# A change to a kernel

A Trainium2 kernel in raw Bass. Each change is traced through the code before it is run; then its result is given, and at the end why.

## The inputs

From the reference program:

~~~python
kernel_name = 'mk_vit_tower_postln_d2_tok_img768_r4_66b065'
~~~

The reference program's inputs, by name, type and shape:

~~~text
x: float32 [32, 3, 84, 84]
L0_tok_conv_w: float32 [192, 3, 16, 16]
L0_tok_conv_b: float32 [192]
L0_tok_pos_table: float32 [1024, 192]
L0_attn_Wq: float32 [192, 48]
L0_attn_Wkv: float32 [192, 384]
L0_attn_Wproj: float32 [192, 192]
L0_attn_bproj: float32 [192]
L0_ffn_Wg: float32 [192, 8]
L0_ffn_W1: float32 [8, 192, 768]
L0_ffn_b1: float32 [8, 768]
L0_ffn_W2: float32 [8, 768, 192]
L0_ffn_b2: float32 [8, 192]
L1_attn_Wq: float32 [192, 384]
L1_attn_Wk: float32 [192, 384]
L1_attn_Wv: float32 [192, 192]
L1_attn_lambda_p: float32 [12, 1, 1]
L1_attn_Wo: float32 [192, 192]
L1_attn_bo: float32 [192]
L1_ffn_Wg: float32 [8, 192]
L1_ffn_bg: float32 [8]
L1_ffn_Wqkv: float32 [576, 192]
L1_ffn_bqkv: float32 [576]
L1_ffn_Wproj: float32 [192, 192]
L1_ffn_bproj: float32 [192]
L1_ffn_A: float32 [8, 16, 192]
L1_ffn_ba: float32 [8, 16]
L1_ffn_Bm: float32 [8, 576, 16]
L1_ffn_bb: float32 [8, 576]
~~~

## The kernel

This version passes the check below. Parts that the changes do not touch are left out, as marked.

~~~python
from contextlib import ExitStack
import concourse.bass as bass
from concourse import mybir
F32 = mybir.dt.float32
F32R = mybir.dt.float32r
BF16 = mybir.dt.bfloat16
I32 = mybir.dt.int32
ALU = mybir.AluOpType
ACT = mybir.ActivationFunctionType
AX = mybir.AxisListType
B, CIN, IMG, PATCH = 32, 3, 84, 16
SIDE = 32
NB = IMG // PATCH
N = NB * NB
T = B * N
C = 192
CA, CB = 128, C - 128
KP = CIN * PATCH * PATCH
KCH = KP // 128
# ... lines 20 to 22 left out
IG = 4
# ... lines 24 to 31 left out
NBLK = (TOPK * T - E) // 128 + E
# ... lines 33 to 46 left out
HQ = 4
# ... lines 48 to 53 left out
CONSTS = [("ident", 128), ("mask1", HQ), ("iota8", E), ("wp0ta", 256), ("wp0tb", 256), ("resa", RES_A), ("resb", RES_B)]
MOEC = [("tri", 128), ("every", 128), ("iota128", 128), ("ids", 3 * PICKS), ("thr", THR), ("before", (E + 1) * E), ("over", E),
# ... lines 56 to 59 left out
W1A = [("wq1", 2 * C), ("wk1", 2 * C), ("wv1", C), ("wo1", C), ("lam", H1), ("wa2", 128), ("wg2", E),
# ... lines 61 to 64 left out
def view(ap, dims):
    return bass.AP(tensor=ap.tensor, offset=ap.offset, ap=[list(ap.ap[0])] + [list(d) for d in dims])
def build(nc, io):
    with ExitStack() as ctx:
        def sb(name, shape, dt=F32, scope=ctx):
            return scope.enter_context(nc.sbuf_tensor(name, shape, dt))
        def sem(name):
            return ctx.enter_context(nc.semaphore(name))
        ps = ctx.enter_context(nc.psum_tensor("ps", [128, 8, 512], F32))
# ... lines 74 to 89 left out
        thresholds, before, over_base = (col(moec, MOEC, n) for n in ("thr", "before", "over"))
# ... lines 91 to 100 left out
        lam_raw = col(w1a, W1A, "lam")
# ... lines 102 to 106 left out
        lam_exp = sb("lam_exp", [128, H1])
        lam = sb("lam", [128, 2, 3, HQ])
# ... lines 109 to 123 left out
        s0 = view(h_tok[:, 0, 0:1], [[16 * D0, 2], [D0, 16], [1, D0]])
        e0 = view(x_tok[:, 0, 0:1], [[16 * D0, 2], [D0, 16], [1, D0]])
# ... lines 126 to 138 left out
        p1 = sb("p1", [128, 2, 3, HQ, 32], scope=late)
# ... lines 140 to 150 left out
        st1 = sb("st1", [128, 2, 4, 24], scope=late)
# ... lines 152 to 158 left out
        with ExitStack() as first:
            pat = sb("pat", [128, KCH, C + T], scope=first)
            pos_t = sb("pos_t", [128, 2, N + 1], scope=first)
            pos = sb("pos", [128, 2, N], scope=first)
            wkv_hi = sb("wkv_hi", [128, 2, KV], F32R, scope=first)
            wkv_lo = sb("wkv_lo", [128, 2, KV], F32R, scope=first)
            warm = sb("warm", [128, 128], scope=first)
            minus_mean = sb("minus_mean", [128, 128], scope=first)
            x0_hi = sb("x0_hi", [CA, 32 * B], F32R, scope=first)
            x0_lo = sb("x0_lo", [CA, 32 * B], F32R, scope=first)
            x0_tail = sb("x0_tail", [128, 32 * B], F32R, scope=first)
# ... lines 170 to 198 left out
        k_bd = sb("k_bd", [128, 3, HQ, T])
# ... lines 200 to 231 left out
        kv_act, kv_dve = sem("kv_act"), sem("kv_dve")
        q0_ready = sem("q0_ready")
        q0_act, q0_dve = sem("q0_act"), sem("q0_dve")
        s0_ready, s0_act, s0_dve = sem("s0_ready"), sem("s0_act"), sem("s0_dve")
        s0_shifted, s0_exp = sem("s0_shifted"), sem("s0_exp")
        inv_ready, a0_ready, a0_last = sem("inv_ready"), sem("a0_ready"), sem("a0_last")
        a0T_ready, a0T_done = sem("a0T_ready"), sem("a0T_done")
        o0_ready, o0_act, o0_dve = sem("o0_ready"), sem("o0_act"), sem("o0_dve")
        proj_ready = sem("proj_ready")
        summed = sem("summed")
        centred, wp_gated, wp_gates = sem("centred"), sem("wp_gated"), sem("wp_gates")
        centre_ready, shift_back_ready = sem("centre_ready"), sem("shift_back_ready")
        veps_ready, rstd_ready = sem("veps_ready"), sem("rstd_ready")
        x_ready = sem("x_ready")
        dve_chain = sem("dve_chain")
        x_cast, x_split, x_twice = sem("x_cast"), sem("x_split"), sem("x_twice")
        logits_ready, logits_read = sem("logits_ready"), sem("logits_read")
        shift_ready, gexp_ready, gates_ready = sem("shift_ready"), sem("gexp_ready"), sem("gates_ready")
        gT_ready = sem("gT_ready")
        gT_dve = sem("gT_dve")
        picks_ready, ranks_ready = sem("picks_ready"), sem("ranks_ready")
        onehot_ready, ids_ready = sem("onehot_ready"), sem("ids_ready")
        ranks_read, moved_ready = sem("ranks_read"), sem("moved_ready")
        from_ready, to_ready, expert_ready = sem("from_ready"), sem("to_ready"), sem("expert_ready")
        moec_cast = sem("moec_cast")
        xs_turned, xg_done = sem("xs_turned"), sem("xg_done")
        z_ready, hid_done = sem("z_ready"), sem("hid_done")
        y_ready, ys_done = sem("y_ready"), sem("ys_done")
        y2_half = sem("y2_half")
        wqk_cast, wqk_split = sem("wqk_cast"), sem("wqk_split")
# ... lines 262 to 268 stand in the diff
        o1_ready, o1_done = sem("o1_ready"), sem("o1_done")
        ha_done = sem("ha_done")
        hw_ready, hwT_ready, hw_done = sem("hw_ready"), sem("hwT_ready"), sem("hw_done")
        def wait(eng, s, value):
            if not isinstance(value, int) or value > 0:
                eng.wait_ge(s, value)
        TURN = {2: 0, 3: 1}
        RANK_BANK, IDS_BANK = 6, 7
        HOME, MOVED = slice(0, E), slice(E, NBLK)
        def ids_out(blks):
            return ps[:, IDS_BANK, 0:3 * E] if blks == HOME else ps[:, 4, 256:256 + 3 * NDYN]
        def one_hot_of(blks):
            n = blks.stop - blks.start
            return in_blk[:, PICKS * blks.start:PICKS * blks.stop].rearrange("p (i b) -> p i b", b=n)
        def ids_of(blks):
            n = blks.stop - blks.start
            return blk_ids[:, 3 * PICKS * blks.start:3 * PICKS * blks.stop].rearrange("p (i b v) -> p i b v", b=n, v=3)
        def sum_out(t):
            return ps[0:rows(t), 2 + t // 2, 256 * (t % 2):256 * (t % 2) + LW]
        def sum_of(t):
            return view(sum_out(t), [[RUN, 3], [1, CB]])
        def in_runs(x):
            return x.rearrange("p (r c) -> p r c", r=3)
        def spread(dst, src, j):
            whole = 512 // N
            cut = 512 - whole * N
            if j == 0:
                return [(view(dst[:, 0:1], [[32, whole], [1, N]]), view(src[:, 0:1], [[N, whole], [1, N]])),
                        (dst[:, 32 * whole:32 * whole + cut], src[:, whole * N:512])]
            rest = N - cut
            return [(dst[:, 32 * whole + cut:32 * whole + N], src[:, 0:rest]),
                    (view(dst[:, 32 * (whole + 1):32 * (whole + 1) + 1], [[32, B - whole - 1], [1, N]]),
                     view(src[:, rest:rest + 1], [[N, B - whole - 1], [1, N]]))]
        def dense(x):
            return x.rearrange("p (b n) -> p b n", n=N)
        def unpadded(x):
            return view(x[:, 0:1], [[32, B], [1, N]])
# ... lines 306 to 312 left out
        def images(x, n):
            return view(x[:, 32 * HALF_IMG * n:32 * HALF_IMG * n + 1], [[32, HALF_IMG], [1, N]])
# ... lines 315 to 320 left out
        XT_BANK, Y_BANK = [4, 5], [6, 7]
# ... lines 322 to 326 left out
        def queries_out(quad, n):
            par, a = quad // 2, quad % 2
            rr = slice(32 * quad, 32 * quad + 32)
            return (q0[rr, par, a, 8 * n:8 * n + 8, :],
                    view(ps[rr, 6 + n, N * par:N * par + 1], [[2 * N, 8], [1, N]]))
        def slotted(x, n):
            return view(x[:, 16 * B * n:16 * B * n + 1], [[32, B // 2], [1, N]])
        def dense_half(x, n):
            return view(x[:, HALF * n:HALF * n + 1], [[N, B // 2], [1, N]])
# ... lines 336 to 342 left out
        def reorder(h, half):
            pairs = []
            for rr in range(4):
# ... lines 346 to 350 left out
                pairs.append((view(dst, [[16 * N, 2], [2 * N, B // 4], [1, count]]),
                              view(src, [[512, 2], [2 * N, B // 4], [4, count]])))
            return pairs
        O0_BANK = [6, 0]
        def weighted0(r, gg):
            inv = st0[:, 2 + r % 2, :].rearrange("p (g a i) -> p g i a", i=IG, g=2)[:, gg]
            return (a0[:, r % 2, gg, :, :, 0:D0], e0[:, r % 2].rearrange("p (g a i) e -> p g i a e", i=IG, g=2)[:, gg],
                    bass.AP(tensor=inv.tensor, offset=inv.offset, ap=[list(d) for d in inv.ap] + [[0, D0]]))
# ... lines 359 to 408 left out
        def _(pool):
# ... lines 410 to 440 left out
            for r in range(3):
                pool.wait_ge(inv_ready, r + 1)
                wait(pool, a0T_ready, r - 1)
                for gg in range(2):
                    out, part, inv = weighted0(r, gg)
                    ins = pool.tensor_tensor(out, part, inv, ALU.mult)
                ins.then_inc(a0_ready, 1)
                pool.wait_ge(a0_ready, r + 1)
            def rsqrt(layer, pairs=range(PAIRS)):
                for pair in pairs:
# ... lines 451 to 454 left out
                    if layer == 0:
                        pool.tensor_tensor(shift_back[:, ts], neg_mean[:, ts], rstd[:, ts], ALU.mult).then_inc(shift_back_ready, 1)
# ... lines 457 to 481 left out
            for j in range(NBLK):
# ... lines 483 to 494 left out
                if j == 11:
                    fill(p1[:, :, :, :, N:32], 0.0, vbd_zero)
                    fill(lam[:, :, :, :], 1.0, vbd_zero)
                if j == 12:
                    fill(ob[CB:CB + 1, :], 1.0, vbd_zero)
                if j == 13:
                    fill(hwT[:, :], 0.0, vbd_zero)
                if j == 14:
                    fill(xpa[:, :], 0.0, vbd_zero)
                if j == 15:
                    fill(xpb[0:CB, :], 0.0, vbd_zero)
            pool.wait_ge(y_ready, NBLK)
            fill(qT[:, :, :, HALF:HALF + 8], 0.0, vbd_zero)
            fill(xt_lo[CB:128, :].bitcast(F32), 0.0, vbd_zero)
            rsqrt(1, range(2))
            def low_parts(n):
                pool.wait_ge(x_cast, 3 * n + 1)
                if n == 0:
                    pool.wait_ge(ch_act, 2)
                else:
                    pool.wait_ge(ch_dve, 2)
                pool.tensor_tensor(tokens(x_lo, n), images(xpa, n), tokens(x_hi, n).bitcast(F32), ALU.subtract).then_inc(x_split, 1)
                pool.wait_ge(x_cast, 3 * n + 2)
                pool.tensor_tensor(tokens(xt_lo[0:CB], n), images(xpb[0:CB], n), tokens(xt_hi[0:CB], n).bitcast(F32), ALU.subtract).then_inc(x_split, 1)
            def place_values(call, n, first, last):
                pool.wait_ge(v_flat, 4 * call + 2 * n + 2)
                if call:
                    pool.wait_ge(o1_ready, G)
                pool.wait_ge(x_split, 2 * n + 2)
                for k in range(first, last):
                    i, h = k // HQ, k % HQ
                    src = view(v_f[32 * i:32 * i + 32, 4 * n, 16 * h:16 * h + 1], [[C, 4], [64, 3], [1, 16]])
                    dst = view(v_bd[32 * h:32 * h + 32, 4 * n * IG + i, 0, 16 * h:16 * h + 1], [[IG * C, 4], [64, 3], [1, 16]])
# ... lines 528 to 539 stand in the diff
            place_values(0, 0, 0, 16)
            low_parts(1)
            add_sets(0)
            pool.wait_ge(qk_act, 5)
            for h in range(HQ):
                pool.tensor_tensor(k_bd[:, 0, h, HALF:2 * HALF], hwT[:, 0:HALF],
                                   view(head_mask1[:, h:h + 1], [[0, HALF]]), ALU.mult).then_inc(qk_pool, 1)
            add_sets(1)
            pool.wait_ge(p1_ready, 2)
            place_values(0, 1, 0, 4)
            add_sets(2)
            pool.wait_ge(p1_ready, 3)
            place_values(0, 1, 4, 7)
            add_sets(3)
            pool.wait_ge(p1_ready, 4)
            place_values(0, 1, 7, 16)
            for g in range(4, G):
                add_sets(g)
            rsqrt(2)
            place_values(1, 0, 0, 16)
            place_values(1, 1, 0, 16)
            rsqrt(3)
        PREP = 12
        PROJ_BANKS = [6, 7, 6, 7]
        def last_group(t):
            return (128 * t + rows(t) - 1) // GT
        @block.tensor
        def _(pe):
            def keep_busy(bank, n, width=128):
                for _ in range(n):
                    pe.matmul(ps[:, bank, 0:width], ident, w1a[:, 0:width] if width > 128 else ident, start=True, stop=True)
            def to_channels(layer, first, tiles):
                for t in tiles:
# ... lines 573 to 582 left out
                    pe.transpose(ps[:, first + t // 4, at:at + n], x_tok[0:n, t, 0:CA], ident[0:n, 0:n])
                    pe.transpose(ps[0:CB, first + 2 + t // 4, at:at + n], x_tok[0:n, t, CA:C], ident[0:n, 0:n]).then_inc(xT_ready, 1)
# ... lines 585 to 589 left out
            for k in range(KCH):
                hi, lo = pat_hi[:, k % 2, :], pat_lo[:, k % 2, :]
                first, final = k == 0, k == KCH - 1
                for n in range(2):
                    tok = slice(WC + HALF * n, WC + HALF * n + HALF)
                    pe.wait_ge(pat_high, 3 * k + n + 2)
                    pe.matmul(ps[:, n, 0:HALF], hi[:, 0:CA], hi[:, tok], start=first, stop=False)
                pe.wait_ge(pat_low, 4 * k + 2)
                for n in range(2):
                    tok = slice(WC + HALF * n, WC + HALF * n + HALF)
                    pe.matmul(ps[:, n, 0:HALF], lo[:, 0:CA], hi[:, tok], start=False, stop=False)
                    pe.matmul(ps[:, 2 + n, 0:HALF], hi[:, CA:WC], hi[:, tok], start=first, stop=False)
# ... lines 602 to 671 left out
            def project0(t):
                n = rows(t)
                for s in range(2):
                    mm = pe.matmul(sum_out(t), view(o0[:, 256 * t + s:256 * t + s + 1], [[2, n]]), wp0[:, s, :],
# ... lines 676 to 727 left out
            for t in range(TT - 1):
                pe.matmul(ps[:, RANK_BANK, E * (t + 1):E * (TT + 1)].rearrange("p (t e) -> p t e", e=E), every, view(pick_mask[:, t, :], [[0, TT - t], [1, E]]),
# ... lines 730 to 742 left out
            def turn_rows(j):
                pe.wait_ge(gathered[j % XBUF], 16 * (j // XBUF + 1))
                wait(pe, xg_done, 3 * (j - 1))
                bank = XT_BANK[j % 2]
                pe.transpose(ps[:, bank, 0:128], xs[:, j % XBUF, 0:CA], ident)
                pe.transpose(ps[0:CB, bank, 128:256], xs[:, j % XBUF, CA:C], ident).then_inc(xs_turned, 1)
# ... lines 749 to 810 left out
            def scores(call, g, slots, last=True):
                if g >= 2:
                    pe.wait_ge(s1_shifted, G * call + g - 1)
                for bank, slot, row, stack in slots:
                    for i in range(IG):
# ... lines 816 to 818 left out
                        mm = pe.matmul(ps[32 * i:32 * i + 32, 2 * (g % 2) + bank, 4 * N * slot:4 * N * slot + 4 * N],
# ... lines 820 to 822 left out
            def turn(call, g):
                n = G * call + g
                pe.wait_ge(p1_ready, n + 1)
                if g >= 1:
                    pe.wait_ge(p1T_done, n)
                for b in range(3):
                    mm = pe.transpose(ps[:, 4, 128 * b:128 * b + 128], p1[:, g % 2, b, :, :], ident[:, :])
# ... lines 830 to 863 left out
                for t in range(TT):
                    if last_group(t) + 4 > G + 2:
                        project(call, t, wa, wb)
            to_channels(2, 4, range(4))
            pe.wait_ge(wlate_in, 32)
            pe.wait_ge(ch_act, 2)
            first_v = [(xpa, wv1a), (xpb[0:CB + 1], wv1b)]
            values(0, 0, first_v, 0)
            values(0, 0, first_v, 1).then_inc(v_ready, 1)
            pe.wait_ge(vbd_zero, 16)
            pe.wait_ge(wqk_split, 2)
            def split_job(n, job):
                kind, stack = QK_ORDER[job]
                at = (2 * C if kind == "k" else 0) + 128 * stack
                cols, tok = slice(at, at + 128), slice(n * HALF, n * HALF + HALF)
                out = ps[:, QK_BANKS[n][job], 0:HALF]
                if job == 0:
                    pe.wait_ge(x_cast, 3 * n + 3)
                pe.matmul(out, wqk_hi[:, cols], x_hi[:, tok], start=True, stop=False)
                pe.matmul(out, wqk_lo[:, cols], x_hi[:, tok], start=False, stop=False)
                pe.matmul(out, wqk_tail[:, cols], xt_hi[:, tok], start=False, stop=False)
                if job == 0:
                    pe.wait_ge(x_split, 2 * n + 2)
                pe.matmul(out, wqk_hi[:, cols], x_lo[:, tok], start=False, stop=False)
                pe.matmul(out, wqk_tail[:, cols], xt_lo[:, tok], start=False, stop=True).then_inc(qk_ready, 1)
            for job in range(4):
                split_job(0, job)
            pe.wait_ge(qk_dve, 1)
            split_job(0, 4)
# ... lines 893 to 899 stand in the diff
            scores(0, 0, slots1)
            scores(0, 1, slots1)
            pe.wait_ge(ch_dve, 2)
            values(0, 1, first_v, 0)
            values(0, 1, first_v, 1).then_inc(v_ready, 1)
            scores(0, 2, slots1)
            split_job(1, 0)
            split_job(1, 1)
            pe.wait_ge(qk_act, 5)
            split_job(1, 2)
            scores(0, 3, slots1)
            pe.wait_ge(v_flat, 4)
            turn(0, 0)
            pe.wait_ge(qk_act, 6)
            split_job(1, 3)
            pe.wait_ge(s1_shifted, 3)
            split_job(1, 4)
            pe.wait_ge(qk_act, 7)
            split_job(1, 5)
            times_v(0, 0)
            turn(0, 1)
            pe.wait_ge(qk_act, 8)
            pe.wait_ge(qk_pool, HQ)
            scores(0, 4, slots1[0:4], last=False)
            scores(0, 5, slots1[0:4], last=False)
            times_v(0, 1)
            pe.wait_ge(qk_act, 10)
            scores(0, 4, slots1[4:])
            scores(0, 5, slots1[4:])
            turn(0, 2)
# ... lines 930 to 932 left out
            scores(0, 6, slots1)
            times_v(0, 3)
            scores(0, 7, slots1)
# ... lines 936 to 1032 left out
        def _(act):
            def copy(out, in_):
                return act.activation(out, in_, ACT.Copy)
            def channels_out(layer, first):
                for j in range(2):
                    act.wait_ge(xT_ready, TURN[layer] * TT + (4 if j == 0 else TT))
                    outs = spread(xpa, ps[:, first + j, :], j)
# ... lines 1040 to 1135 left out
            act.activation(lam_exp[:, :], lam_raw[:, :], ACT.Exp).then_inc(lam_ready, 1)
# ... lines 1137 to 1142 left out
            def channels_out_half(first, last):
                if first == 4:
# ... lines 1145 to 1147 left out
                for out, in_ in spread(xpa, ps[:, first, :], 0):
                    ins = copy(out, in_)
                ins.then_inc(ch_act, 1)
                for out, in_ in spread(xpb[0:CB], ps[0:CB, first + 2, :], 0):
# ... lines 1152 to 1168 left out
            def keys_done(m, stack, n, src):
                for h in range(HQ):
                    ins = act.activation(k_bd[0:m, stack, h, n * HALF:n * HALF + HALF], src, ACT.Copy, scale=head_mask1[0:m, h:h + 1])
                ins.then_inc(qk_act, 1)
            def exp_out(call, g):
                act.wait_ge(s1_shifted, G * call + g + 1)
                if call == 0 and g >= 2:
                    act.wait_ge(p1_ready, g - 1)
# ... lines 1177 to 1284 left out
        def _(dve):
            links = [0]
            def link(ins):
                links[0] += 1
                ins.then_inc(dve_chain, 1)
                dve.wait_ge(dve_chain, links[0])
            def over(ap, n):
                return bass.AP(tensor=ap.tensor, offset=ap.offset, ap=[list(d) for d in ap.ap] + [[0, n]])
            dve.memset(warm[:, :], 0.0).then_inc(warm_set, 1)
            dve.memset(minus_mean[:, :], -1.0 / C).then_inc(warm_set, 1)
            for k in range(KCH):
# ... lines 1296 to 1305 left out
                if k == 3:
                    dve.wait_ge(pos_in, 16)
                    for s, m in ((0, CA), (1, CB)):
                        dve.tensor_scalar(pos[0:m, s, :], pos_t[0:m, s, 0:N], pos_t[0:m, s, N:N + 1], None, ALU.add).then_inc(pos_ready, 1)
# ... lines 1310 to 1313 left out
            def x0_out(n):
                tok = slice(HALF * n, HALF * n + HALF)
                dense0 = lambda x: x.rearrange("p (b t) -> p b t", t=N)
                again = lambda m, s: view(pos[0:m, s, 0:1], [[0, B // 2], [1, N]])
                dve.wait_ge(conv_done, n + 1)
                dve.tensor_tensor(dense0(xpa[:, tok]), dense0(ps[:, n, 0:HALF]), again(CA, 0), ALU.add).then_inc(x0_done, 1)
# ... lines 1320 to 1322 left out
                dve.tensor_tensor(dense0(xpb[0:CB, tok]), dense0(xpb[0:CB, tok]), again(CB, 1), ALU.add).then_inc(tail_summed, 1)
                dve.wait_ge(tail_summed, n + 1)
                dve.tensor_tensor(xpb[0:CB, tok], xpb[0:CB, tok], ps[0:CB, 2 + n, 0:HALF], ALU.add).then_inc(x0_done, 1)
# ... lines 1326 to 1336 left out
            def shift0(r):
# ... lines 1338 to 1341 left out
                dve.tensor_tensor(s0[:, r % 2], round_of(r), over(st0[:, 0, :], D0), ALU.subtract).then_inc(s0_shifted, 1)
            def norm0(r):
                dve.wait_ge(s0_exp, r + 1)
                link(dve.tensor_reduce(st0[:, 1, :], e0[:, r % 2], AX.X, ALU.add))
                ins = dve.reciprocal(st0[:, 2 + r % 2, :], st0[:, 1, :])
# ... lines 1347 to 1351 left out
                for gg in range(2):
                    out, part, inv = weighted0(r, gg)
                    ins = dve.tensor_tensor(out, part, inv, ALU.mult)
# ... lines 1355 to 1363 left out
            dve.tensor_tensor(res_a[:, LOGIT_AT:RES_A], ps[:, 7, 480:480 + E], wg0a, ALU.add).then_inc(centred, 1)
            dve.tensor_tensor(res_b[0:CB, 0:E], ps[0:CB, 7, 480:480 + E], wg0b[0:CB], ALU.add).then_inc(centred, 1)
# ... lines 1366 to 1382 left out
            def channels_out(layer, first):
                for j in range(2):
                    dve.wait_ge(xT_ready, TURN[layer] * TT + (4 if j == 0 else TT))
                    n = 512 if j == 0 else T - 512
                    outs = spread(xpb[0:CB], ps[0:CB, first + 2 + j, :], j)
# ... lines 1388 to 1396 left out
            def stats_of(layer, pair, first, res):
                t0, t1 = 2 * pair, min(2 * pair + 2, TT)
                n = rows(t0)
                if layer == 1:
                    dve.wait_ge(y2_in[pair], 16 * TOPK)
                    for t in range(t0, t1):
                        ins = dve.scalar_tensor_tensor(h_tok[0:n, t, :], y2[0:n, t, 0, :], pick_at[0:n, 1, t:t + 1], res[0:n, t, :], ALU.mult, ALU.add)
                    ins.then_inc(y2_half, 1)
                    dve.wait_ge(y2_half, pair + 1)
                    for t in range(t0, t1):
                        ins = dve.scalar_tensor_tensor(h_tok[0:n, t, :], y2[0:n, t, 1, :], pick_at[0:n, 1, TT + t:TT + t + 1], h_tok[0:n, t, :], ALU.mult, ALU.add)
# ... lines 1408 to 1410 left out
                else:
                    dve.wait_ge(proj_ready, (layer - (layer > 1)) * TT + t1)
                    dve.tensor_tensor(h_tok[0:n, t0:t1, :], ps[0:n, first, 0:(t1 - t0) * C].rearrange("p (t c) -> p t c", c=C),
                                      res[0:n, t0:t1, :], ALU.add).then_inc(summed, 1)
# ... lines 1415 to 1422 left out
                if layer == 0:
                    dve.tensor_scalar(neg_mean[:, t0:t1], mv[:, t0:t1, 0], -1.0, None, ALU.mult)
                dve.tensor_scalar(veps[:, t0:t1], mv[:, t0:t1, 1], EPS, None, ALU.add).then_inc(veps_ready, 1)
            def normalized(layer, pair):
                dve.wait_ge(rstd_ready, PAIRS * layer + pair + 1)
                for t in range(2 * pair, min(2 * pair + 2, TT)):
                    n = rows(t)
                    dve.tensor_scalar(x_tok[0:n, t, :], h_tok[0:n, t, :], mv[0:n, t, 0:1], rstd[0:n, t:t + 1],
                                      ALU.subtract, ALU.mult).then_inc(x_ready, 1)
# ... lines 1432 to 1437 left out
            def two_picks():
                raw = view(ps[:, 2, LOGIT_AT:LOGIT_AT + 1], [[256, TT], [1, E]])
                W = lambda k: gate_w[:, k, 0:TT, :]
                S = lambda k: gate_s[:, k, 0:TT]
                grid = view(iota8[:, 0:1], [[0, TT], [1, E]])
                dve.wait_ge(proj_ready, TT)
                link(dve.tensor_reduce(S(0), raw, AX.X, ALU.max))
                dve.tensor_tensor(W(0), raw, over(S(0), E), ALU.subtract).then_inc(logits_read, 1)
                dve.wait_ge(logits_read, 1)
                link(dve.scalar_tensor_tensor(W(7), W(0), 0.0, grid, ALU.is_ge, ALU.mult))
                link(dve.tensor_reduce(S(2), W(7), AX.X, ALU.min))
                link(dve.tensor_tensor(W(3), grid, over(S(2), E), ALU.is_equal))
                link(dve.scalar_tensor_tensor(W(5), W(3), -3.0e38, W(0), ALU.mult, ALU.add))
                link(dve.tensor_reduce(S(1), W(5), AX.X, ALU.max))
                link(dve.tensor_tensor(W(6), W(5), over(S(1), E), ALU.is_equal))
                link(dve.tensor_tensor(W(7), W(6), grid, ALU.mult))
                link(dve.tensor_reduce(S(3), W(7), AX.X, ALU.min))
                link(dve.tensor_tensor(W(4), grid, over(S(3), E), ALU.is_equal))
                dve.tensor_tensor(pick_mask[:, :, :], W(3), W(4), ALU.add).then_inc(picks_ready, 1)
            def pick_gates():
                W = lambda k: gate_w[:, k, 0:TT, :]
                S = lambda k: gate_s[:, k, 0:TT]
                dve.wait_ge(gexp_ready, 1)
                link(dve.tensor_reduce(S(4), W(2), AX.X, ALU.add))
                link(dve.reciprocal(S(5), S(4)))
                link(dve.tensor_tensor(W(7), W(2), over(S(5), E), ALU.mult))
                link(dve.tensor_tensor(W(6), W(3), W(4), ALU.add))
                dve.tensor_tensor(gates[:, 0:TT, :], W(7), W(6), ALU.mult).then_inc(gates_ready, 1)
# ... lines 1466 to 1469 left out
            def gating(n, factor):
                tiles = G
                W = lambda k: gate_w[:, k, 0:tiles, :] if k else ha[:, :, 128:128 + E]
                S = lambda k: gate_s[:, k, 0:tiles]
                grid = view(iota8[:, 0:1], [[0, tiles], [1, E]])
                dve.wait_ge(ha_done, 3)
                link(dve.tensor_reduce(S(0), W(0), AX.X, ALU.max))
                dve.tensor_tensor(W(1), W(0), over(S(0), E), ALU.subtract).then_inc(shift_ready, 1)
                for pick in range(2):
                    src, top, hot = W(0) if pick == 0 else W(5), S(pick), W(3 + pick)
                    if pick:
                        link(dve.scalar_tensor_tensor(W(5), W(3), -3.0e38, W(0), ALU.mult, ALU.add))
                        link(dve.tensor_reduce(S(1), W(5), AX.X, ALU.max))
                    link(dve.tensor_tensor(W(6), src, over(top, E), ALU.is_equal))
                    link(dve.tensor_tensor(W(7), W(6), grid, ALU.mult))
                    link(dve.tensor_reduce(S(2 + pick), W(7), AX.X, ALU.min))
                    link(dve.tensor_tensor(hot, grid, over(S(2 + pick), E), ALU.is_equal))
                link(dve.tensor_tensor(W(6), W(3), W(4), ALU.add))
                dve.wait_ge(gexp_ready, n + 1)
                link(dve.tensor_reduce(S(4), W(2), AX.X, ALU.add))
                link(dve.reciprocal(S(5), S(4)))
                link(dve.tensor_tensor(W(7), W(2), over(S(5), E), ALU.mult))
                dve.scalar_tensor_tensor(gates[:, 0:tiles, :], W(7), factor, W(6), ALU.mult, ALU.mult).then_inc(gates_ready, 1)
# ... lines 1493 to 1498 left out
            def slots_of(ranks):
                link(dve.tensor_tensor(picked[:, :, :, :], hot, view(ranks, [[0, TOPK], [1, TT * E]]).rearrange("p k (t e) -> p k t e", e=E), ALU.mult))
                link(dve.tensor_reduce(as_picks(pick_at[:, 0, :]), picked[:, :, :, :], AX.X, ALU.add))
                link(dve.scalar_tensor_tensor(as_picks(slots[:, 0, :]), first_e, 128.0, as_picks(pick_at[:, 0, :]), ALU.mult, ALU.add))
                link(dve.tensor_scalar(slots[:, 1, :], slots[:, 0, :], 7, None, ALU.arith_shift_right))
            def ids_in(blks, at):
                n = blks.stop - blks.start
                link(dve.tensor_tensor(one_hot_of(blks), over(at, n), view(iota_blk[:, blks], [[0, PICKS], [1, n]]), ALU.is_equal))
                return dve.tensor_tensor(ids_of(blks), over(one_hot_of(blks), 3), view(ids, [[3, PICKS], [0, n], [1, 3]]), ALU.mult)
            def rows_found(blks, count):
# ... lines 1509 to 1512 left out
                dve.tensor_tensor(from_row[:, blks], found[:, blks, 0], found[:, blks, 1], ALU.add).then_inc(from_ready, 1)
                link(dve.scalar_tensor_tensor(unused[:, blks], found[:, blks, 2], 0.0, spare_row[:, blks], ALU.is_equal, ALU.mult))
                link(dve.tensor_tensor(unused[:, blks], unused[:, blks], found[:, blks, 0], ALU.add))
                dve.scalar_tensor_tensor(to_row[:, blks], unused[:, blks], -2048.0, found[:, blks, 2], ALU.add, ALU.add).then_inc(to_ready, 1)
            slots_of(ps[:, RANK_BANK, 0:1])
            link(dve.scalar_tensor_tensor(as_picks(home[:, :]), as_picks(pick_at[:, 0, :]), 128.0, first_e, ALU.is_lt, ALU.mult))
            link(dve.scalar_tensor_tensor(slot_row[:, :], slots[:, 1, :], -128.0, slots[:, 0, :], ALU.mult, ALU.add))
            ids_in(HOME, home[:, :])
            for k in range(TOPK):
                part = slice(TT * k, TT * k + TT)
                dve.tensor_tensor(in_row[:, part, :], over(slot_row[:, part], 128), view(iota128, [[0, TT], [1, 128]]), ALU.is_equal).then_inc(onehot_ready, 1)
            dve.wait_ge(rstd_ready, PAIRS)
            dve.tensor_tensor(gate_w[:, 1, 0:TT, :], gate_w[:, 0, 0:TT, :], over(rstd[:, :], E), ALU.mult).then_inc(shift_ready, 1)
            rows_found(HOME, 1)
            def move_overflow():
                link(dve.tensor_tensor(over_cmp[:, :].rearrange("p (e m) -> p e m", m=THR), over(totals, THR), view(thresholds, [[0, E], [1, THR]]), ALU.is_gt))
                link(dve.tensor_reduce(over_count[:, :], over_cmp[:, :].rearrange("p (e m) -> p e m", m=THR), AX.X, ALU.add))
                link(dve.tensor_tensor(over_part[:, :, :], view(over_count[:, :], [[0, E + 1], [1, E]]), before.rearrange("p (i n) -> p i n", i=E + 1), ALU.mult))
                link(dve.tensor_reduce(over_at[:, :], over_part[:, :, :], AX.X, ALU.add))
                link(dve.scalar_tensor_tensor(over_to[:, :], over_at[:, 0:E], 128.0, over_base, ALU.mult, ALU.add))
                link(dve.scalar_tensor_tensor(places[:, 0], rank, 128.0, view(over_to[:, :], [[0, TT], [1, E]]), ALU.is_ge, ALU.mult))
                dve.tensor_tensor(places[:, 1], rank, places[:, 0], ALU.add).then_inc(ranks_read, 1)
                dve.wait_ge(ranks_read, 1)
                slots_of(places[:, 1, 0, 0:1])
                ids_in(MOVED, slots[:, 1, :]).then_inc(moved_ready, 1)
            def moved_rows():
                rows_found(MOVED, 2)
                link(dve.tensor_tensor(blk_cmp[:, :, :], view(over_at[:, 1:E + 1], [[0, NDYN], [1, E]]), over(iota_blk[:, E:NBLK], E), ALU.is_le))
                link(dve.tensor_reduce(blk_sum[:, :], blk_cmp[:, :, :], AX.X, ALU.add))
                dve.tensor_scalar(blk_expert[:, :], blk_sum[:, :], float(E - 1), None, ALU.min).then_inc(expert_ready, 1)
            def gates_of_picks():
                pick_gates()
                dve.wait_ge(gates_ready, 1)
                link(dve.tensor_tensor(picked[:, :, :, :], hot, view(gates[:, 0, 0:1], [[0, TOPK], [1, TT * E]]).rearrange("p k (t e) -> p k t e", e=E), ALU.mult))
                dve.tensor_reduce(as_picks(pick_at[:, 1, :]), picked[:, :, :, :], AX.X, ALU.add)
            def turned(j):
                dve.wait_ge(xs_turned, j + 1)
                wait(dve, z_ready, j - 1)
                bank = XT_BANK[j % 2]
                dve.tensor_copy(xga[:, j % 2, :], ps[:, bank, 0:128]).then_inc(xg_done, 1)
                for r0 in (0, CB):
                    dve.tensor_copy(xgb[r0:r0 + CB, j % 2, :], ps[0:CB, bank, 128:256]).then_inc(xg_done, 1)
            turned(0)
            turned(1)
            move_overflow()
            for j in range(NBLK):
                if j == 2:
                    moved_rows()
                if j % 2 == 0 and j + 2 < NBLK:
                    turned(j + 2)
                    turned(j + 3)
                if j == 2:
                    gates_of_picks()
# ... lines 1566 to 1573 stand in the diff
                dve.tensor_tensor(ys[:, j % YBUF, :], ps[:, Y_BANK[j % 2], 0:C], weights(j)[:, B2_AT:B2_AT + C], ALU.add).then_inc(ys_done, 1)
            for half in (range(2), range(2, PAIRS)):
                for pair in half:
                    stats_of(1, pair, None, x_tok)
                for pair in half:
                    normalized(1, pair)
            def keys_out(bank, stack, n):
                src = ps[:, bank, 0:HALF]
                dve.tensor_tensor(k_bd[:, stack, :, n * HALF:n * HALF + HALF], view(src, [[0, HQ], [1, HALF]]),
                                  over(head_mask1[:, :], HALF), ALU.mult).then_inc(qk_dve, 1)
            dve.wait_ge(qk_ready, 1)
            keys_out(QK_BANKS[0][0], 0, 0)
            dve.wait_ge(qk_ready, 4)
            keys_out(QK_BANKS[0][3], 2, 0)
            dve.wait_ge(xT_ready, TT)
            for out, in_ in spread(xpa, ps[:, 5, :], 1):
                ins = dve.tensor_copy(out, in_)
            ins.then_inc(ch_dve, 1)
            for out, in_ in spread(xpb[0:CB], ps[0:CB, 7, :], 1):
                ins = dve.tensor_copy(out, in_)
            ins.then_inc(ch_dve, 1)
            def attention(call, two_sets):
                def shift(g):
                    n = G * call + g
                    dve.wait_ge(s1_ready, n + 1)
                    first = 2 * (g % 2)
                    if two_sets:
                        parts = [(0, 24, view(ps[:, first, 0:1], [[512, 2], [N, 12], [1, N]]))]
                    else:
                        parts = [(0, 8, view(ps[:, first, 0:1], [[N, 8], [1, N]])), (8, 12, view(ps[:, first + 1, 0:1], [[N, 4], [1, N]]))]
                    for a, b, src in parts:
                        top = st1[:, g % 2, 0, a:b]
                        s = s1[:, g % 2, a:b, :]
                        if two_sets:
                            top2 = top.rearrange("p (a b) -> p a b", a=2)
                            s = s.rearrange("p (a b) m -> p a b m", a=2)
                        else:
                            top2 = top
                        link(dve.tensor_reduce(top2, src, AX.X, ALU.max))
                        ins = dve.tensor_tensor(s, src, over(top2, N), ALU.subtract)
                    ins.then_inc(s1_shifted, 1)
                def norm(g):
                    n = G * call + g
                    k = 24 if two_sets else 12
                    dve.wait_ge(s1_exp, n + 1)
# ... lines 1619 to 1630 stand in the diff
                                          over(inv[:, 0:8].rearrange("p (a b) -> p a b", a=2), N), ALU.mult)
                        dve.tensor_tensor(p[:, 1, :, 0:N], e[:, 8:12], over(inv[:, 8:12], N), ALU.mult).then_inc(p1_ready, 1)
                if two_sets:
                    shift(0)
                    shift(1)
                    norm(0)
                    shift(2)
                    norm(1)
                    shift(3)
                    norm(2)
                    norm(3)
                    shift(4)
                    shift(5)
                    norm(4)
                    shift(6)
                    norm(5)
                    shift(7)
                    norm(6)
                    norm(7)
                else:
                    for step in range(G + 1):
                        if step < G:
                            shift(step)
                        if step >= 1:
                            norm(step - 1)
            attention(0, True)
            layernorm(2, PROJ_BANKS, x_tok)
            dve.wait_ge(xT_ready, 2 * TT)
            for out, in_ in spread(xpb[0:CB], ps[0:CB, 3, :], 1):
                ins = dve.tensor_copy(out, in_)
            ins.then_inc(ch_dve, 1)
            gating(1, ADAPT)
            def adapt(n):
                dve.wait_ge(gates_ready, 2)
                g0, k = 4 * n, 4
                src = view(ha[:, g0, 0:1], [[128 + E, k], [R, E], [1, R]])
                dve.tensor_tensor(hw_tok[:, g0:g0 + k, :].rearrange("p g (e r) -> p g e r", r=R), src, over(gates[:, g0:g0 + k, :], R), ALU.mult).then_inc(hw_ready, 1)
            def gates_out(n):
                dve.wait_ge(gT_ready, 1 + n)
                dve.tensor_copy(xpb[96:104, 512 * n:512 * n + 512], ps[0:E, 0, :]).then_inc(gT_dve, 1)
            adapt(0)
            gates_out(0)
            adapt(1)
            gates_out(1)
            dve.wait_ge(qk_ready, 13)
            keys_out(FF_BANKS[0][0], 0, 0)
            dve.wait_ge(qk_ready, 14)
            dve.tensor_tensor(k_bd[0:64, 1, :, 0:HALF], view(ps[0:64, FF_BANKS[0][1], 0:HALF], [[0, HQ], [1, HALF]]),
                              over(head_mask1[0:64, :], HALF), ALU.mult).then_inc(qk_dve, 1)
            attention(1, False)
            layernorm(3, PROJ_BANKS, x_tok)
def kernel(**inputs):
    import numpy as np
    import concourse.bacc as bacc
    from concourse.bass_utils import run_bass_kernel_spmd as run
    a = {k: np.asarray(v) for k, v in inputs.items()}
    crop = NB * PATCH
    x = a["x"][:, :, :crop, :crop].reshape(B, CIN, NB, PATCH, NB, PATCH)
    tok = np.arange(T)
    row = np.arange(128)
    at = np.arange(NB) * SIDE // NB
    pos = a["L0_tok_pos_table"].reshape(SIDE, SIDE, C)[at][:, at].reshape(N, C)
    def stacked(w):
        w = w.reshape(C, 2, C)
        return np.concatenate([w[:, 0, :128], w[:, 1, :128], w[:, 0, 128:], w[:, 1, 128:]], axis=1)
    def cut(w):
        return np.concatenate([w[..., :CA], w[..., C:C + CA], w[..., C + CA:2 * C], w[..., CA:C], w[..., 2 * C:]], axis=-1)
    def pack(rows, cols, parts):
        out = np.zeros((rows, sum(w for _, w in cols)), np.float32)
        c = 0
        for name, width in cols:
            for r, v in parts[name]:
                out[r:r + v.shape[0], c:c + width] = v
            c += width
        return out
    wq0 = np.zeros((C, 2, 2, 32), np.float32)
    wq0[:, :, :, :D0] = a["L0_attn_Wq"].reshape(C, 1, 2, D0)
    wp0 = np.zeros((4, 32, 2, C), np.float32)
    wp0[:, :D0] = a["L0_attn_Wproj"].reshape(2, 4, D0, C).transpose(1, 2, 0, 3)
    wp0[0, D0, 0] = a["L0_attn_bproj"]
    wp0 = wp0.reshape(128, 2, C)
    wp0_runs = np.zeros((128, 2, 3, RUN), np.float32)
    wp0_runs[..., :CB] = wp0.reshape(128, 2, 3, CB)
    wp0_t = wp0.transpose(2, 1, 0).reshape(C, 256)
    res_a = np.zeros((128, 2, RUN), np.float32)
    res_a[:, :, :CB] = np.eye(128).reshape(128, 2, CB)
    res_b = np.zeros((CB, RUN), np.float32)
    res_b[:, E:] = np.eye(CB)
    full = {
        "wkv0": a["L0_attn_Wkv"], "wq0": wq0.reshape(C, 128), "wg0": a["L0_ffn_Wg"],
        "wq1": stacked(a["L1_attn_Wq"]), "wk1": stacked(a["L1_attn_Wk"]), "wv1": a["L1_attn_Wv"],
        "wo1": a["L1_attn_Wo"], "wg2": a["L1_ffn_Wg"].T, "wa2": a["L1_ffn_A"].reshape(E * R, C).T,
        "wqkv": cut(a["L1_ffn_Wqkv"].T), "wp2": a["L1_ffn_Wproj"].T,
    }
    bias = {"wo1": a["L1_attn_bo"], "wg2": a["L1_ffn_bg"], "wa2": a["L1_ffn_ba"].reshape(-1),
            "wqkv": cut(a["L1_ffn_bqkv"]), "wp2": a["L1_ffn_bproj"]}
    top = {k: [(0, v[:CA])] for k, v in full.items()}
    low = {k: [(0, v[CA:])] + ([(CB, bias[k][None])] if k in bias else []) for k, v in full.items()}
    top["wp0"] = [(0, wp0_runs.reshape(128, 2, 3 * RUN)[:, :, :LW].reshape(128, 2 * LW))]
    top["lam"] = [(0, np.broadcast_to(a["L1_attn_lambda_p"].reshape(1, H1), (128, H1)))]
    top["wbm"] = [(0, cut(a["L1_ffn_Bm"].transpose(0, 2, 1).reshape(E * R, 3 * C)))]
    low["wqkv"].append((96, cut(a["L1_ffn_bb"])))
    consts = {
        "ident": [(0, np.eye(128))],
        "mask1": [(0, row[:, None] % 64 // D1 == np.arange(HQ)[None, :])],
        "iota8": [(0, np.tile(np.arange(E) - E, (128, 1)))],
        "wp0ta": [(0, wp0_t[:CA])], "wp0tb": [(0, wp0_t[CA:])],
        "resa": [(0, res_a.reshape(128, RES_A))], "resb": [(0, res_b)],
    }
    everywhere = lambda v: [(0, np.broadcast_to(np.asarray(v, np.float32).reshape(1, -1), (128, np.size(v))))]
    e_of, blk = np.arange(E), np.arange(NBLK)
    first_id = np.concatenate([T * k + 128 * np.arange(TT) for k in range(TOPK)])
    moec = {
        "tri": [(0, row[:, None] < row[None, :])], "every": [(0, np.ones((128, 128)))],
        "iota128": everywhere(row), "thr": everywhere(128 * np.arange(1, THR + 1)),
        "before": everywhere(e_of[None, :] < np.arange(E + 1)[:, None]),
        "over": everywhere(128 * (E - 1 - e_of)), "iota_blk": everywhere(blk - E),
        "ids": [(0, np.stack([np.broadcast_to(row[:, None], (128, PICKS)), np.broadcast_to(first_id % T, (128, PICKS)),
                              np.broadcast_to(first_id + 2048, (128, PICKS))], axis=-1).reshape(128, -1))],
        "spare_row": [(0, 2048 + TOPK * T + 128 * blk[None, :] + row[:, None])],
    }
    w1, w2 = a["L0_ffn_W1"], a["L0_ffn_W2"]
    tails = w1[:, CA:].reshape(E, CB, 2, HID // 2).transpose(0, 2, 1, 3).reshape(E, 128, HID // 2)
    b1 = a["L0_ffn_b1"].reshape(E, HC, 128).transpose(0, 2, 1)
    wt = np.concatenate([w1[:, :CA], tails, w2.reshape(E, HC, 128, C).transpose(0, 2, 1, 3).reshape(E, 128, HC * C), b1,
                         np.zeros((E, 128, B2_AT - B1_AT - HC), np.float32), np.broadcast_to(a["L0_ffn_b2"][:, None, :], (E, 128, C))], axis=2)
    pos_t = np.zeros((2, 128, N + 1), np.float32)
# ... lines 1758 to 1760 left out
    arrays = {
        "pat": np.concatenate([a["L0_tok_conv_w"].reshape(C, KP).T, x.transpose(1, 3, 5, 0, 2, 4).reshape(KP, T)], axis=1),
        "pos_t": pos_t.transpose(1, 0, 2).reshape(128, 2 * (N + 1)),
        "consts": pack(128, CONSTS, consts),
        "w0a": pack(128, W0A, top), "w0b": pack(CB + 1, W0B, low),
        "w1a": pack(128, W1A, top), "w1b": pack(104, W1B, low),
# ... lines 1767 to 1770 left out
    for name, v in arrays.items():
        feed[f"in_{name}"] = np.ascontiguousarray(v)
# ... lines 1773 to 1778 left out
    return r.results[0]["out"].reshape(B, N, C)
~~~

## The check

Each version is built for the chip and then run in the instruction-level simulator with its race detector on. The run must end, and the outputs must be finite and agree with the reference within bounds. A version can fail by a data race, a semaphore race, a deadlock, NaN or inf, wrong values, a read of memory that it has not written, or a refusal by the build. The simulator fills memory that was never written with NaN and refuses most reads of bytes that still belong to an earlier tile.

## Change 1, to the kernel above

~~~diff
--- before.py
+++ after.py
@@ -262,7 +262,7 @@
         lam_ready = sem("lam_ready")
         ch_act, ch_dve = sem("ch_act"), sem("ch_dve")
         v_ready, v_flat, v_placed = sem("v_ready"), sem("v_flat"), sem("v_placed")
-        e_scaled = sem("e_scaled")
+        e_inv, e_scaled, p1_part = sem("e_inv"), sem("e_scaled"), sem("p1_part")
         qk_ready, qk_act, qk_dve, qk_pool = sem("qk_ready"), sem("qk_act"), sem("qk_dve"), sem("qk_pool")
         s1_ready, s1_shifted, s1_exp = sem("s1_ready"), sem("s1_shifted"), sem("s1_exp")
         p1_ready, p1T_ready, p1T_done = sem("p1_ready"), sem("p1T_ready"), sem("p1T_done")
@@ -528,12 +528,16 @@
                     pool.tensor_copy(dst, src).then_inc(v_placed, 1)
                     pool.wait_ge(v_placed, 32 * call + 16 * n + k + 1)
             def add_sets(g):
-                pool.wait_ge(e_scaled, g + 1)
+                pool.wait_ge(e_inv, g + 1)
                 if g >= 2:
                     pool.wait_ge(p1T_ready, g - 1)
                 blk = e1[:, g % 2, :, :].rearrange("p (a b c) m -> p a b c m", a=2, b=3)
-                pool.tensor_tensor(p1[:, g % 2, 0:2, :, 0:N], blk[:, :, 0], blk[:, :, 1], ALU.add)
-                pool.tensor_tensor(p1[:, g % 2, 2, :, 0:N], blk[:, 0, 2], blk[:, 1, 2], ALU.add).then_inc(p1_ready, 1)
+                p = p1[:, g % 2, :, :, 0:N]
+                inv = view(st1[:, g % 2, 2, 0:1], [[HQ, 3], [1, HQ], [0, N]])
+                pool.tensor_tensor(p, blk[:, 0], inv, ALU.mult).then_inc(p1_part, 1)
+                pool.wait_ge(p1_part, g + 1)
+                pool.wait_ge(e_scaled, g + 1)
+                pool.tensor_tensor(p, p, blk[:, 1], ALU.add).then_inc(p1_ready, 1)
             low_parts(0)
             pool.wait_ge(x_split, 2)
             rsqrt(1, range(2, PAIRS))
@@ -893,7 +897,7 @@
             pe.wait_ge(qk_act, 1)
             split_job(0, 5)
             to_channels(2, 4, range(4, TT))
-            slots1 = [(0, 0, 0, 0), (1, 0, 64, 0), (0, 1, 0, 1), (1, 1, 64, 1), (0, 2, 0, 2), (1, 2, 64, 2)]
+            slots1 = [(0, 0, 0, 0), (1, 1, 64, 1), (0, 1, 64, 0), (1, 0, 0, 1), (0, 2, 0, 2), (1, 2, 64, 2)]
             pe.wait_ge(v_flat, 2)
             pe.wait_ge(qk_act, 4)
             pe.wait_ge(qk_dve, 2)
@@ -1566,8 +1570,7 @@
                 if j == 15:
                     dve.wait_ge(lam_ready, 1)
                     dve.wait_ge(vbd_zero, 10)
-                    for bank, slot, h in ((0, 1, 0), (1, 1, 4), (1, 2, 8)):
-                        link(dve.tensor_scalar(lam[:, bank, slot, :], lam_exp[:, h:h + HQ], -1.0, None, ALU.mult))
+                    link(dve.tensor_scalar(lam[:, 1, :, :].rearrange("p b c -> p (b c)"), lam_exp[:, :], -1.0, None, ALU.mult))
                 dve.wait_ge(y_ready, j + 1)
                 if j >= YBUF:
                     dve.wait_ge(scattered[j % YBUF], 16 * (j // YBUF))
@@ -1619,12 +1622,14 @@
                     e = e1[:, g % 2, 0:k, :]
                     total, inv, coef = (st1[:, g % 2, j, 0:k] for j in (1, 2, 3))
                     link(dve.tensor_reduce(total, e, AX.X, ALU.add))
-                    link(dve.reciprocal(inv, total))
                     p = p1[:, g % 2]
                     if two_sets:
-                        link(dve.tensor_tensor(coef, inv, lam[:, :, :, :].rearrange("p a b c -> p (a b c)"), ALU.mult))
-                        dve.tensor_tensor(e, e, over(coef, N), ALU.mult).then_inc(e_scaled, 1)
+                        dve.reciprocal(inv, total).then_inc(e_inv, 1)
+                        dve.wait_ge(e_inv, g + 1)
+                        link(dve.tensor_tensor(coef[:, 12:24], inv[:, 12:24], lam[:, 1, :, :].rearrange("p b c -> p (b c)"), ALU.mult))
+                        dve.tensor_tensor(e[:, 12:24], e[:, 12:24], over(coef[:, 12:24], N), ALU.mult).then_inc(e_scaled, 1)
                     else:
+                        link(dve.reciprocal(inv, total))
                         dve.wait_ge(p1T_ready, n - 1)
                         dve.tensor_tensor(view(p[:, 0, 0, 0:1], [[256, 2], [32, HQ], [1, N]]),
                                           e[:, 0:8].rearrange("p (a b) m -> p a b m", a=2),
~~~

### Trace

1. The diff, in order.
 - Semaphores: `e_inv` and `p1_part` join `e_scaled`.
 - Pool `add_sets(g)`: waits for `e_inv`, multiplies e1's first twelve sets by `inv` into `p1[:, g%2]`, increments and waits for `p1_part`, waits for `e_scaled`, then adds the second twelve sets in place.
 - PE `slots1`: a new assignment of (bank, slot) to (row, stack).
 - DVE at j == 15: three negations into `lam` become one, into `lam[:, 1]`.
 - DVE `norm`: in `two_sets` the reciprocal increments `e_inv`; `coef` and the scaling cover only 12:24. In the other branch the reciprocal keeps its `link`.

2. Shapes. `IMG // PATCH` = 5, so N = 25 and T = 800. `p` is partition × 3 × 4 × 25 out of rows padded to 32. `blk[:, 0]` is partition × 3 × 4 × 25. `inv` is `view(st1[:, g % 2, 2, 0:1], [[HQ, 3], [1, HQ], [0, N]])`, steps 4, 1, 0, covering elements 0..11. All three agree at three free dims. The operands are SBUF fp32, so GpSimd, which cannot touch PSUM, may run both instructions. Zero-step inputs already occur in its `weighted0` multiply. The old `lam_exp[:, h:h+HQ]` with h = 8 ended at 12, and `lam_exp` is [128, H1]. Is H1 12? The `lam` input carries H1 columns, and C = 192 with three runs of four heads gives 12, which is also the flattened `lam[:, 1]`.

3. Does the algebra survive the slot move? `stacked` makes stack 0 the first 128 columns of set one, stack 1 those of set two, and stack 2 the two 64-column tails.
 - Old: bank 0 slots 0 and 1 held heads 0-3 of sets one and two; bank 1 slots 0 and 1 held heads 4-7; slot 2 held heads 8-11, one set per bank.
 - New bank 0: slot 0 = (row 0, stack 0), heads 0-3; slot 1 = (row 64, stack 0), heads 4-7; slot 2 = (row 0, stack 2), heads 8-11. All set one.
 - New bank 1: slot 0 = (row 0, stack 1), heads 0-3; slot 1 = (row 64, stack 1), heads 4-7; slot 2 = (row 64, stack 2), heads 8-11. All set two.
 `shift` still reads `[[512, 2], [N, 12], [1, N]]`, so sets 0..11 are bank 0 and 12..23 bank 1. The negated `lam_exp` lies in `lam[:, 1]` in head order 0..11, matching 12..23. Then p = e_one·inv + e_two·(−lam·inv), and p1's three blocks remain heads 0-3, 4-7, 8-11. `turn` and `times_v` see the same layout.

4. Are the keys ready for the split groups? `scores(0, 4, slots1[0:4], last=False)` comes before `qk_act` reaches 10. The new first four entries use stacks 0, 1, 0, 1, the same set as the old four; `slots1[4:]` is unchanged and is stack 2. Groups 0 and 1 start after the same waits. The place of the `s1_ready` increment is in lines left out, but the last entry of each list slice keeps its position class and `last` is untouched.

5. The new order puts different row tiles into one bank, where before row 0 always wrote bank 0 and row 64 bank 1 (for even g). The Trainium skill's PSUM page says different row tiles must not write one bank × quadrant at the same time. Can they? Per quadrant i the sequence is: A = row 0→bank 0, B = row 64→bank 1, C = row 64→bank 0, D = row 0→bank 1, E = row 0→bank 0, F = row 64→bank 1.
 - C against A: C needs the row-64 tile that B occupies, so C streams behind B. The TensorE page says matmuls start and end in program order, so A ends no later than B.
 - D against B: D is issued after C, which had to follow B.
 - E against C: E follows D on the row-0 tile, and D ends after C.
 - F against D: F is issued after E, which follows D.
 Each same-bank pair of differing rows thus has a matmul between them that shares a row tile with the second or the first. Between groups the banks are `2 * (g % 2) + bank`: group 5's four entries use banks 2 and 3 after group 4's 0 and 1. Then group 4's remaining E comes after `times_v(0, 1)`, with the order held. No overlap is shown. No bank × quadrant holds an open accumulation, as far as the printed call shows; the operand lines are left out.

6. `e_inv` counts. `norm` in call 0 runs g = 0..7 once each, giving 1..8. DVE waits for g + 1 right after its own increment, so the reciprocal is complete before `coef` reads it. Pool at g = 0 waits for 1, at g = 4 for 5, at g = 7 for 8. Call 1 never touches it. `p1_part` is raised and awaited only on Pool: g + 1 each time. `e_scaled` still gets one increment per g and is awaited before the add. Nothing can overshoot.

7. Who orders Pool's read of e1 and `inv`? DVE waited for `s1_exp >= g+1`, reduced with a `link`, took the reciprocal, and incremented `e_inv`; so ACT's exponentials and `inv` precede Pool's multiply. Meanwhile DVE writes `e[:, 12:24]` in place while Pool reads sets 0..11: disjoint bytes. `coef` is row 3 of st1 and `inv` row 2.

8. Could DVE overwrite `inv` for g + 2 while Pool still multiplies for g? `st1[:, g%2, 2]` is shared. `norm(2)` waits for `s1_exp >= 3`; `exp_out(0, 2)` first waits `act.wait_ge(p1_ready, g - 1)` = 1, raised at the end of `add_sets(0)`. At g = 7: `exp_out` waits for 6, so `add_sets(5)` is over before e1[1] and st1[1] are rewritten. `shift(g + 2)` may come earlier but writes row 0 of st1 and `s1`. Closed by that ACT wait.

9. p1 reuse. `pool.wait_ge(p1T_ready, g - 1)` stands before the multiply, the new first writer, so turn g − 2 has finished reading. PE reads p1 only at `p1_ready >= n + 1`, raised by the add, which itself follows `p1_part` and so the multiply. Pad columns 25..31 are still zeroed by `fill(p1...)` and written by neither instruction.

10. `lam`. Pool's 1.0 fill, `vbd_zero` 10 and `lam_ready` are still awaited before the single negation, and `link` completes it. `lam[:, 0]` loses its reader. In call 1, the linked reciprocal precedes its consumers as before, and `layernorm(2, ...)` waits on projections that depend on every call-0 `p1_ready`, so Pool's last `inv` read is past.

11. Deadlock? DVE's new wait is on itself. Pool waits for `e_inv(g)` and `e_scaled(g)`; DVE's `norm(g)` needs exponentials that need only `p1_ready` g − 1. Group 2 needs `add_sets(0)`, which needs `norm(0)`, issued before. No cycle appears.

12. Weighing. The riskiest new access is the mixing of row tiles in one score bank; in-order matmul completion together with the interleaving of the new `slots1` closes it. Next is `inv` read by Pool, closed by `act.wait_ge(p1_ready, g - 1)`. The forecast is a pass; the remaining risk is how the left-out matmul operand lines treat the new slot pairing.

Verdict before the run: it passes the check (chance of passing: 86 in 100).

### Result

The version failed with a data race.

~~~text
PsumBankConflict: PSUM bank conflict (core 0): PE WRITE(ps) and the earlier PE WRITE(ps) both use PSUM bank 0, partitions 0-31, and nothing orders them: the earlier instruction is PE instruction #766 and engine PE is only synchronized with PE instructions through #759. PSUM collision: two Tensor Engine matmuls from different row tiles (stationary operands at SBUF partitions 0 and 64, tiling mode 64x32) write the same PSUM bank quadrant (partitions 0-31 and 0-31) without ordering. The PE array runs different row tiles of one tiling mode concurrently; on trn2 this is NRT error 1004 (PSUM_COLLISION) at 4 or more fp32 columns per matmul and silently wrong sums at 1-2 columns.
Prior Instruction I-1870 :  PE Matmult wait:S[qk_dve]>=2 out=[dt.float32@ps_set:[[4096, 32], [1, 100]]] in=[dt.float32@k_bd_set:[[9600, 64], [800, 4], [1, 25]], dt.float32@qT_set:[[2448, 64], [1, 32]]] start_tensor_calc=True stop_tensor_calc=True tile_size=(64, 32) tile_position=(0, 0) 
Current Instruction I-1878 :  PE Matmult out=[dt.float32@ps_set+100:[[4096, 32], [1, 100]]] in=[dt.float32@k_bd_set+614400:[[9600, 64], [800, 4], [1, 25]], dt.float32@qT_set+156672:[[2448, 64], [1, 32]]] start_tensor_calc=True stop_tensor_calc=True tile_size=(64, 32) tile_position=(64, 0) 
~~~

## Trying a fix

The message names two matmuls of score group 0. I-1870 is entry A of `slots1` (row 0, bank 0, slot 0, i = 0). I-1878 comes eight matmuls later: entry C, row 64 (614400 / 9600 = 64), columns from 100, also bank 0 and partitions 0-31. The new `slots1` pairs each bank with both row tiles; the old one kept row 0 in bank 0 and row 64 in bank 1. Step 5 leans on program order, but row tiles run concurrently, and entry B, writing bank 1, gives no completion of A. D against B, E against C and F against D have the same fault. The set-per-bank layout needs both rows, so each row change within a bank needs a completion wait or an explicit drain. The order B, C, A, D, E, F puts these waits inside calls, also when groups 4 and 5 are split.

~~~diff
--- before.py
+++ after.py
@@ -264,4 +264,5 @@
         v_ready, v_flat, v_placed = sem("v_ready"), sem("v_flat"), sem("v_placed")
         e_inv, e_scaled, p1_part = sem("e_inv"), sem("e_scaled"), sem("p1_part")
+        row_done = sem("row_done")
         qk_ready, qk_act, qk_dve, qk_pool = sem("qk_ready"), sem("qk_act"), sem("qk_dve"), sem("qk_pool")
         s1_ready, s1_shifted, s1_exp = sem("s1_ready"), sem("s1_shifted"), sem("s1_exp")
@@ -813,8 +814,15 @@
                     mm = pe.matmul(out, padded(x, g), w, start=(k == 0 and g % 2 == 0), stop=(k == len(terms) - 1), skip_group_check=True)
                 return mm
+            row_turns = [0]
             def scores(call, g, slots, last=True):
+                prev_row = None
                 if g >= 2:
                     pe.wait_ge(s1_shifted, G * call + g - 1)
                 for bank, slot, row, stack in slots:
+                    if call == 0 and prev_row is not None and row != prev_row:
+                        row_turns[0] += 1
+                        mm.then_inc(row_done, 1)
+                        pe.wait_ge(row_done, row_turns[0])
+                    prev_row = row
                     for i in range(IG):
                         tok = GT * g + N * i
@@ -898,5 +906,5 @@
             split_job(0, 5)
             to_channels(2, 4, range(4, TT))
-            slots1 = [(0, 0, 0, 0), (1, 1, 64, 1), (0, 1, 64, 0), (1, 0, 0, 1), (0, 2, 0, 2), (1, 2, 64, 2)]
+            slots1 = [(1, 1, 64, 1), (0, 1, 64, 0), (0, 0, 0, 0), (1, 0, 0, 1), (0, 2, 0, 2), (1, 2, 64, 2)]
             pe.wait_ge(v_flat, 2)
             pe.wait_ge(qk_act, 4)
~~~

C completes before A, and D and E complete before F. These two waits per group cover every mixed-row pair in a bank, and a split group gets one in each part. Reuse two groups later stays behind `s1_shifted`. Each new wait follows its own increment on PE, so counts match and no cycle arises. The remaining risks are left-out lines of `scores` that already attach an increment to a boundary matmul, and a fault in the Pool path that the first one hid. Chance of passing: 86 in 100.

The patched version passed the check.

The pass confirms that completion waits at the two row changes of a group, with the new order, satisfy the check; the patched version was not run on a chip. The patch orders the matmuls that the message names and keeps the set-per-bank layout and the Pool and DVE parts of the change; only the order of the `slots1` entries differs. The wait between E and F is there for D, which shares a bank with F; E does not. The waits are made only for call 0; the slot lists of call 1 are left out, so for those the pass is the only evidence. The reordering and the waits were not tested apart.

## Why change 1 failed

The rule that decides the case is in the Trainium skill's PSUM page: matmuls from different row tiles may not access one PSUM bank quadrant at the same time, and software must synchronize them. Disjoint columns do not help.

The starting kernel met the rule without a wait, because within a group its `slots1` tied row 0 to the first bank and row 64 to the second.

That page measured error 1004 for such writes at four or more columns. The hazard is therefore a chip hazard; whether this exact pair overlaps in time was not run.

The trace in hindsight. Step 5 went wrong. It found the right pairs and named the rule, then closed the first with "C needs the row-64 tile that B occupies, so C streams behind B". That is a timing argument, taken as ordering without checking that the rule accepts such a chain.

The Trainium skill's TensorE page shows matmuls on different row tiles starting about 4 ns apart, so issue order is no substitute for a completion wait. The check did not count the matmuls in between as order either: its message has PE synchronized only through #759, before the earlier write #766. The printed lines of `scores` wait once at the head of a call, and only when `g >= 2`. The step had itself noted that the old list kept each row in its own bank, which was the protection being removed.

Step 12 repeated the error by calling the hazard closed. Steps 3 and 6 to 9 hold, and the patched version passed with the Pool and DVE parts of the change untouched.

To carry over. When a change reassigns row-tiled matmuls to PSUM banks, tabulate row tile against bank × quadrant for every pair between waits. Two different row tiles of one tiling mode in one bank × quadrant need a completion wait or an explicit drain between them. The wait may be on a later matmul than the first writer, as the wait on E covers D, but issue order, in-order completion or a matmul in between should not be counted as ordering without such a wait.
